# A change to a kernel

A Trainium2 kernel in raw Bass. Each change is traced through the code before it is run; then its result is given, and at the end why.

## The inputs

The reference program's inputs, by name, type and shape:

~~~text
L0_attn_hidden_states: float32 [4, 512, 128]
L0_attn_attention_mask: int32 [4, 512]
L0_attn_Wk: float32 [128, 128]
L0_attn_bk: float32 [128]
L0_attn_Wka: float32 [128, 128]
L0_attn_bka: float32 [128]
L0_attn_Wv: float32 [128, 128]
L0_attn_bv: float32 [128]
L0_attn_gamma: float32 [128]
L0_attn_beta: float32 [128]
L0_ffn_weights: float32 [128, 128]
L0_ffn_scale: float32 [128]
L0_ffn_bias: float32 [128]
L1_attn_Wq: float32 [4, 128, 128]
L1_attn_bq: float32 [4, 128]
L1_attn_Wk: float32 [4, 128, 128]
L1_attn_bk: float32 [4, 128]
L1_attn_Wv: float32 [4, 128, 128]
L1_attn_bv: float32 [4, 128]
L1_attn_Wo: float32 [4, 128, 128]
L1_attn_bo: float32 [4, 128]
L1_attn_W1: float32 [4, 128, 512]
L1_attn_b1: float32 [4, 512]
L1_attn_W2: float32 [4, 512, 128]
L1_attn_b2: float32 [4, 128]
L1_attn_g1: float32 [4, 128]
L1_attn_be1: float32 [4, 128]
L1_attn_g2: float32 [4, 128]
L1_attn_be2: float32 [4, 128]
L1_attn_gf: float32 [128]
L1_attn_bef: float32 [128]
L1_ffn_gate_w: float32 [128, 8]
L1_ffn_w1: float32 [8, 128, 512]
L1_ffn_w2: float32 [8, 512, 128]
~~~

## The kernel

This version passes the check below. Parts that the changes do not touch are left out, as marked.

~~~python
import concourse.bass as bass
from concourse import mybir
from contextlib import ExitStack
D = 128
B = 4
S = 512
NT = S // 128
L = 4
FF = 512
NF = FF // 128
HEADS = 16
HD = D // HEADS
Q4 = 4
C = 32
NC = S // C
E = 8
CAP = 2 * S // E
LN_EPS = 1e-5
ATT_EPS = 1e-6
MAX_VAL = 100.0
UNITS = L * B
PARTS = 3
RING = 8
LN_EXP = "natural_log_exp_and_others"
def build(nc, a, out):
# ... lines 26 to 28 left out
    ALU = mybir.AluOpType
    ACT = mybir.ActivationFunctionType
    AX = mybir.AxisListType
    ctx = ExitStack()
    with ctx:
        def sb(name, shape, dt=f32):
            return ctx.enter_context(nc.sbuf_tensor(name, shape, dt))
        def pb(name):
            return ctx.enter_context(nc.psum_tensor(name, [128, 512], f32))
        def sem(name):
            return ctx.enter_context(nc.semaphore(name))
# ... lines 40 to 49 left out
        ln_eps = sb("ln_eps", [128, NT])
        minus_half = sb("minus_half", [128, NT])
        w0 = sb("w0", [128, 4, 128])
        w0_sign = sb("w0_sign", [128, 128])
        cols0 = sb("cols0", [128, 5])
        bka_s = sb("bka_s", [128, 1])
        rows0 = sb("rows0", [128, 5, 128])
        w_qkv = sb("w_qkv", [128, 3, 128])
        w_o = sb("w_o", [128, 128])
        w_1 = sb("w_1", [128, FF])
# ... lines 60 to 71 left out
        xT = sb("xT", [128, B, S])
        res = sb("res", [128, B, NT, 128])
        x2 = sb("x2", [128, B, NT, 128])
# ... lines 75 to 100 left out
        hidden = sb("hidden", [128, NF, S])
# ... lines 102 to 111 left out
        bn0 = sb("bn0", [128, B, NT, 6])
        mv0 = sb("mv0", [128, B, NT, 2])
        lv0 = sb("lv0", [128, B, NT])
        rs0 = sb("rs0", [128, B, NT])
        logits_max = sb("logits_max", [128, B * NT])
        gate_e = sb("gate_e", [128, B, NT, E])
        gate_sum = sb("gate_sum", [128, B * NT])
        gate_inv = sb("gate_inv", [128, B * NT])
# ... lines 120 to 128 left out
        x_in = probs[:, :, :].rearrange("p (b t) d -> p b t d", b=B)
        z0 = state_blk[:, :, :].rearrange("p (b t) d -> p b t d", b=B)
        hT = keys_g[:, :, :, :].rearrange("p (b n) g c -> p b (n g c)", b=B)
        keys0 = hidden
        vals0 = we_1[:, 0:4, :]
        ka0 = we_1[:, 4:8, :]
        cum0 = we_2[:, 0:4, :, :].rearrange("p a f d -> p a (f d)")
        kw0 = we_2[:, 4:8, :, :].rearrange("p a f d -> p a (f d)")
        def flat_bf(t, dims):
            return t.rearrange(dims).bitcast(bf16)
# ... lines 139 to 159 left out
        banks = [bank_q, bank_k, bank_tm, bank_tr, bank_kv, bank_s[0], bank_s[1], bank_o]
        def tiles(bank):
            return bank[:, :].rearrange("p (t d) -> p t d", d=128)
        def over_tiles(row):
            return row.unsqueeze(1).broadcast_to([128, NT, 128])
        ld_x = [sem(f"ld_x{b}") for b in range(B)]
        ld_w0 = sem("ld_w0")
        ld_c0 = sem("ld_c0")
        ld_r0 = sem("ld_r0")
# ... lines 169 to 179 left out
        d_bn = sem("d_bn")
        d_mv = sem("d_mv")
        d_lv = sem("d_lv")
        d_rs = sem("d_rs")
        d_z = sem("d_z")
        p_a = sem("p_a")
        a_hT = sem("a_hT")
        a_key = sem("a_key")
        v_val = sem("v_val")
        v_bka = sem("v_bka")
        v_sgn = sem("v_sgn")
        a_ka = sem("a_ka")
        a_ew = sem("a_ew")
        v_cum = sem("v_cum")
        a_lc = sem("a_lc")
        v_t = sem("v_t")
        a_kw = sem("a_kw")
        g_pk = sem("g_pk")
        v_pool = sem("v_pool")
        g_prod = sem("g_prod")
        v_y = sem("v_y")
        a_x1T = sem("a_x1T")
        v_sc = sem("v_sc")
        g_bi = sem("g_bi")
        v_cl = sem("v_cl")
        pe_q = sem("pe_q")
        pe_k = sem("pe_k")
# ... lines 207 to 230 left out
        s_xT = sem("s_xT")
# ... lines 232 to 257 left out
        s_res = sem("s_res")
# ... lines 259 to 262 left out
        f_bn = sem("f_bn")
        f_mv = sem("f_mv")
        f_lv = sem("f_lv")
        f_ve = sem("f_ve")
        f_rs = sem("f_rs")
        f_z = sem("f_z")
        f_g = sem("f_g")
        f_b = sem("f_b")
# ... lines 271 to 298 left out
        pe_sc = sem("pe_sc")
        m_sc = sem("m_sc")
        block = ctx.enter_context(nc.Block())
        def unit(l, b):
            return l * B + b
        def of_unit(u):
            return u // B, u % B
# ... lines 306 to 312 left out
            dst = values_g[32 * g:32 * g + 32, :, :, :, :].rearrange("p (t r) j g d -> p t r j g d", r=4)
            return eng.tensor_copy(dst[:, :, r, :, g, :], src[:, :, :, g, :])
        gate_flat = gate_t[:, :, :].rearrange("p t k -> p (t k)")
        def h_e(e):
            return hidden if e % 2 == 0 else he_b
        he_b = v_blk[:, :, :, :].rearrange("p t c d -> p t (c d)")
        @block.sync
        def _(sp):
            x_v = a["x"].rearrange("b (t p) d -> b p t d", p=128)
            for b in range(B):
                sp.dma_start(x_in[:, b, :, :], x_v[b]).then_inc(ld_x[b], 16)
                if b == 0:
                    sp.dma_start(cols0[:, :], a["cols0"]).then_inc(ld_c0, 16)
                    sp.dma_start(w0[:, :, :], a["w0"].rearrange("n i o -> i n o")).then_inc(ld_w0, 16)
            sp.dma_start(rows0[:, :, :], rows_of(a["rows0"])).then_inc(ld_r0, 16)
            sp.dma_start(gate_w[:, :], a["gate_w"]).then_inc(ld_r0, 16)
            for l in range(L):
                if l:
                    sp.wait_ge(s_v, unit(l, 0))
                    sp.wait_ge(s_ke, unit(l, 0))
                sp.dma_start(w_qkv[:, :, :], a["w_qkv"][l].rearrange("n i o -> i n o")).then_inc(ld_a, 16)
                sp.dma_start(cols_a[:, :], a["cols_a"][l]).then_inc(ld_a, 16)
                sp.dma_start(row_v[:, :], rows_of(a["row_v"][l])).then_inc(ld_a, 16)
                if l:
                    sp.wait_ge(pe_wo, unit(l, 0))
                sp.dma_start(w_o[:, :], a["w_o"][l]).then_inc(ld_o, 16)
                if l:
                    sp.wait_ge(s_h, NF * unit(l, 0))
                    sp.wait_ge(s_sh1, l)
                    sp.wait_ge(s_r1, unit(l, 0))
                sp.dma_start(w_1[:, :], a["w_1"][l]).then_inc(ld_1, 16)
                sp.dma_start(cols_1[:, :], a["cols_1"][l]).then_inc(ld_1, 16)
                sp.dma_start(rows_1[:, :, :], rows_of(a["rows_1"][l])).then_inc(ld_1, 16)
                if l:
                    sp.wait_ge(pe_y2, unit(l, 0))
                sp.dma_start(w_2[:, :, :], a["w_2"][l].rearrange("(f p) d -> p f d", p=128)).then_inc(ld_2, 16)
                if l:
                    sp.wait_ge(s_xT, unit(l + 1, 0))
                    sp.wait_ge(s_res, unit(l + 1, 0))
                sp.dma_start(cols_2[:, :], a["cols_2"][l]).then_inc(ld_2v, 16)
                sp.dma_start(rows_2[:, :, :], rows_of(a["rows_2"][l])).then_inc(ld_2v, 16)
                if l == 0:
                    sp.wait_ge(p_a, 5 * B)
                    sp.dma_start(we_1[:, :, :], a["we_1"].rearrange("e i f -> i e f")).then_inc(ld_e, 16)
                    sp.dma_start(we_2[:, :, :, :],
                                 a["we_2"].rearrange("e (f p) d -> p e f d", p=128)).then_inc(ld_e, 16)
            o_v = out.rearrange("b (t p) d -> b p t d", p=128)
            for n in range(B * NT):
                sp.wait_ge(f_z, NT * B + n + 1)
                sp.dma_start(o_v[n // NT, :, n % NT, :], res[:, n // NT, n % NT, :]).then_inc(st_out, 16)
            sp.wait_ge(st_out, 16 * B * NT)
        @block.tensor
        def _(pe):
            def transpose4(bank, src):
                for t in range(NT):
                    mm = pe.transpose(bank[:, t * 128:(t + 1) * 128], src[:, t, :], ident[:, :])
                return mm
# ... lines 370 to 378 left out
            for b in range(B):
                pe.wait_ge(a_key, b + 1)
                pe.matmul(banks[4 + b][:, :], w0[:, 2, :], keys0[:, b, :], start=True, stop=True)\
                    .then_inc(p_a, 1)
            for b in range(B):
                pe.wait_ge(g_prod, b + 1)
                pe.wait_ge(v_val, b + 1)
                transpose4(banks[b], ka0[:, b].rearrange("p (t d) -> p t d", d=128)).then_inc(p_a, 1)
            for b in range(B):
                pe.wait_ge(d_z, NT * (B + b + 1))
                pe.wait_ge(a_ka, b + 1)
                transpose4(banks[4 + b], res[:, b]).then_inc(p_a, 1)
            pe.wait_ge(v_sgn, 2)
            for b in range(B):
                pe.wait_ge(a_x1T, b + 1)
                for t in range(NT):
                    mm = pe.matmul(banks[b][:, t * 128:(t + 1) * 128], xT[:, b, t * 128:(t + 1) * 128],
                                   w0_sign[:, :], start=True, stop=True)
                mm.then_inc(p_a, 1)
            for b in range(B):
                pe.wait_ge(d_z, NT * (2 * B + b + 1))
                transpose4(banks[4 + b], x2[:, b]).then_inc(p_a, 1)
            def project_queries_keys(l, b):
                u = unit(l, b)
                if b == 0:
                    pe.wait_ge(ld_a, 48 * (l + 1))
                pe.wait_ge(s_xT, u + 1)
                if u:
                    pe.wait_ge(s_aT, u)
                pe.matmul(bank_q[:, :], w_qkv[:, 0, :], xT[:, b, :], start=True, stop=True).then_inc(pe_q, 1)
                if u:
                    pe.wait_ge(s_kl, u)
                pe.matmul(bank_k[:, :], w_qkv[:, 1, :], xT[:, b, :], start=True, stop=True).then_inc(pe_k, 1)
# ... lines 412 to 519 left out
            def attention_to_features(l, b):
                u = unit(l, b)
                pe.wait_ge(s_att, u + 1)
                pe.wait_ge(s_ql, u + 1)
                transpose4(bank_q, att).then_inc(pe_aT, 1)
# ... lines 525 to 536 left out
                    mm = pe.matmul(bank_o[:, t * 128:(t + 1) * 128], attT[:, t * 128:(t + 1) * 128],
                                   w_o[:, :], start=True, stop=True)
                mm.then_inc(pe_wo, 1)
            pe.wait_ge(g_bi, B)
            pe.wait_ge(s_xT, B)
            pe.wait_ge(c_wide, 5)
            for u in range(UNITS + 1):
# ... lines 544 to 660 left out
                    expert_down(e - 1)
                if e >= 2:
                    scatter(e - 2)
        @block.scalar
        def _(act):
            def rstd(mv, lv, rs, ready, count, s_lv, s_rs, n):
                act.wait_ge(ready, count)
                act.activation(lv, mv, ACT.Ln, bias=ln_eps[:, 0:1]).then_inc(s_lv, 1)
                act.wait_ge(s_lv, n)
                act.activation(rs, lv, ACT.Exp, scale=-0.5).then_inc(s_rs, 1)
            act.preload_act_table_set(LN_EXP)
            act.wait_ge(c_set, 1)
            for b in range(B):
                rstd(mv0[:, b, :, 1], lv0[:, b, :], rs0[:, b, :], d_mv, NT * (b + 1), d_lv, d_rs, b + 1)
            act.wait_ge(ld_c0, 16)
            for b in range(B):
                act.wait_ge(p_a, b + 1)
                act.activation(hT[:, b], banks[b][:, :], ACT.Identity, bias=cols0[:, 1:2],
                               scale=cols0[:, 0:1]).then_inc(a_hT, 1)
            for b in range(B):
                act.wait_ge(p_a, B + 2 * b + 1)
                act.activation(keys0[:, b, :], banks[4 + b][:, :], ACT.Identity, bias=cols0[:, 2:3])\
                    .then_inc(a_key, 1)
# ... lines 684 to 690 left out
            for b in range(B):
                act.wait_ge(v_cum, b + 1)
                act.activation(cum0[:, b], cum0[:, b], ACT.Ln).then_inc(a_lc, 1)
            for b in range(B):
                act.wait_ge(v_t, b + 1)
                act.activation(kw0[:, b], ka0[:, b], ACT.Exp).then_inc(a_kw, 1)
            for b in range(B):
                rstd(mv0[:, b, :, 1], lv0[:, b, :], rs0[:, b, :], d_mv, NT * (B + b + 1), d_lv, d_rs, B + b + 1)
            for b in range(B):
                act.wait_ge(p_a, 5 * B + b + 1)
                act.activation(xT[:, b, :], banks[4 + b][:, :], ACT.Copy).then_inc(a_x1T, 1)
            for b in range(B):
                rstd(mv0[:, b, :, 1], lv0[:, b, :], rs0[:, b, :], d_mv, NT * (2 * B + b + 1), d_lv, d_rs,
                     2 * B + b + 1)
            for b in range(B):
                act.wait_ge(p_a, 7 * B + b + 1)
                act.activation(xT[:, b, :], banks[4 + b][:, :], ACT.Copy).then_inc(s_xT, 1)
            def norm1(l, b):
                m = unit(l, b)
                rstd(mv1[:, :, 1], lv1[:, :], rs1[:, :], s_mv1, NT * (m + 1), s_lv1, s_rs1, m + 1)
# ... lines 711 to 741 left out
            def attention_to_features(l, b):
                act.wait_ge(pe_aT, unit(l, b) + 1)
                act.activation(attT[:, :], bank_q[:, :], ACT.Copy).then_inc(s_aT, 1)
            def norm2(l, b):
                m = unit(l, b)
                rstd(mv2[:, :, 1], lv2[:, :], rs2[:, :], s_mv2, NT * (m + 1), s_lv2, s_rs2, m + 1)
            def norm2_to_features(l, b):
                m = unit(l, b)
                if b == 0:
                    act.wait_ge(ld_2v, 32 * (l + 1))
                act.wait_ge(pe_z2T, m + 1)
                act.activation(xT[:, b, :], bank_tr[:, :], ACT.Identity, bias=cols_2[:, 1:2],
                               scale=cols_2[:, 0:1]).then_inc(s_xT, 1)
# ... lines 755 to 776 left out
                    attention_to_features(*now)
                if 2 <= u < UNITS - B + 2:
                    norm2_to_features(*old)
            for b in range(B):
                act.wait_ge(pe_x3, b + 1)
                act.activation(xT[:, b, :], banks[b % 2][:, :], ACT.Copy).then_inc(a_x3, 1)
            act.wait_ge(m_gate, 2)
            act.activation(gate_e[:, :, :, :], gate_e[:, :, :, :], ACT.Exp).then_inc(a_gate, 1)
            for b in range(B + 1):
                if b == B:
                    act.wait_ge(m_gate, 5)
                    act.activation(gate_parts[:, 0, :], gate_flat, ACT.Copy).then_inc(a_xh, 1)
                else:
                    act.wait_ge(f_z, NT * (b + 1))
# ... lines 791 to 810 left out
                    act.activation(h_e(e)[:, f, :], banks[4 + n % 2][:, :], ACT.Gelu).then_inc(a_u, 1)
            act.preload_act_table_set(LN_EXP)
            for b in range(B):
                act.wait_ge(f_mv, NT * (2 * B + b + 1))
                act.activation(lv0[:, b, :], mv0[:, b, :, 1], ACT.Ln, bias=ln_eps[:, 0:1]).then_inc(f_lv, 1)
                act.wait_ge(f_lv, b + 1)
                act.activation(rs0[:, b, :], lv0[:, b, :], ACT.Exp, scale=-0.5).then_inc(f_rs, 1)
        @block.vector
        def _(dve):
            def stats(src, bn, mv, s_bn, s_mv, n):
                for t in range(NT):
                    dve.bn_stats(bn[:, t, :], src[:, t, :]).then_inc(s_bn, 1)
                for t in range(NT):
                    dve.wait_ge(s_bn, NT * (n - 1) + t + 1)
                    dve.bn_aggr(mv[:, t, :], bn[:, t, :]).then_inc(s_mv, 1)
            def normalise(dst, src, mv, rs, s_rs, s_z, n):
                dve.wait_ge(s_rs, n)
                for t in range(NT):
                    dve.tensor_scalar(dst[:, t, :], src[:, t, :], mv[:, t, 0:1], rs[:, t:t + 1],
                                      ALU.subtract, ALU.mult).then_inc(s_z, 1)
            for b in range(B):
                dve.wait_ge(ld_x[b], 16)
                stats(x_in[:, b], bn0[:, b], mv0[:, b], d_bn, d_mv, b + 1)
            for b in range(B):
                normalise(z0[:, b], x_in[:, b], mv0[:, b], rs0[:, b], d_rs, d_z, b + 1)
            dve.wait_ge(ld_c0, 16)
            dve.tensor_scalar(bka_s[:, :], cols0[:, 4:5], float(D) ** -0.5, None, ALU.mult).then_inc(v_bka, 1)
            dve.wait_ge(ld_w0, 16)
            dve.tensor_scalar(w0_sign[:, :], w0[:, 3, :], 0.0, 2.0, ALU.is_ge, ALU.mult).then_inc(v_sgn, 1)
            dve.wait_ge(v_sgn, 1)
            dve.tensor_scalar(w0_sign[:, :], w0_sign[:, :], -1.0, None, ALU.add).then_inc(v_sgn, 1)
# ... lines 842 to 850 left out
            for b in range(B):
                dve.wait_ge(a_lc, b + 1)
                dve.tensor_tensor(ka0[:, b], ka0[:, b], cum0[:, b], ALU.subtract).then_inc(v_t, 1)
            for b in range(B):
                dve.wait_ge(g_pk, b + 1)
                dve.tensor_tensor_scan(cum0[:, b], one_row, kw0[:, b], 0.0, ALU.mult, ALU.add)\
                    .then_inc(v_pool, 1)
            for b in range(B):
                dve.wait_ge(p_a, 4 * B + b + 1)
                dve.tensor_tensor(x_in[:, b, :, :], tiles(banks[b]), x_in[:, b, :, :], ALU.add).then_inc(v_y, 1)
                dve.wait_ge(v_y, b + 1)
                stats(x_in[:, b], bn0[:, b], mv0[:, b], d_bn, d_mv, B + b + 1)
            for b in range(B):
                normalise(res[:, b], x_in[:, b], mv0[:, b], rs0[:, b], d_rs, d_z, B + b + 1)
            dve.wait_ge(ld_r0, 32)
            for b in range(B):
                dve.wait_ge(p_a, 6 * B + b + 1)
                dve.tensor_tensor(x_in[:, b, :, :], tiles(banks[b]), over_tiles(rows0[:, 0, :]), ALU.mult)\
                    .then_inc(v_sc, 1)
            for b in range(B):
                dve.wait_ge(g_bi, b + 1)
                dve.tensor_scalar(x_in[:, b, :, :], x_in[:, b, :, :], -MAX_VAL, MAX_VAL, ALU.max, ALU.min)\
                    .then_inc(v_cl, 1)
                dve.wait_ge(v_cl, b + 1)
                dve.tensor_tensor(x_in[:, b, :, :], x_in[:, b, :, :], res[:, b, :, :], ALU.add)\
                    .then_inc(v_y, 1)
                dve.wait_ge(v_y, B + b + 1)
                stats(x_in[:, b], bn0[:, b], mv0[:, b], d_bn, d_mv, 2 * B + b + 1)
            for b in range(B):
                normalise(x2[:, b], x_in[:, b], mv0[:, b], rs0[:, b], d_rs, d_z, 2 * B + b + 1)
            def norm1(l, b):
                m = unit(l, b)
                dve.wait_ge(pe_wo, m + 1)
                dve.wait_ge(s_res, m + 1)
                dve.tensor_tensor(y1[:, :, :], tiles(bank_o), res[:, b, :, :], ALU.add).then_inc(s_y1, 1)
                dve.wait_ge(s_y1, m + 1)
                stats(y1, bn1, mv1, s_bn1, s_mv1, m + 1)
                if m:
                    dve.wait_ge(s_r1m, m)
                normalise(z1, y1, mv1, rs1, s_rs1, s_z1, m + 1)
# ... lines 891 to 958 left out
            def norm2(l, b):
                m = unit(l, b)
                if m:
                    dve.wait_ge(s_res, B + m)
                normalise(z2, y2, mv2, rs2, s_rs2, s_z2, m + 1)
# ... lines 964 to 974 left out
                                  bank_o[:, :].rearrange("p (n e) -> p n e", e=HD),
                                  inv_den[:, :].unsqueeze(2).broadcast_to([128, NT * HEADS, HD]), ALU.mult)\
                    .then_inc(s_att, 1)
            def final_stats(b):
                dve.wait_ge(s_res, UNITS + b + 1)
                stats(res[:, b], bn0[:, b], mv0[:, b], f_bn, f_mv, 2 * b + 1)
            def final_sum(b):
                for t in range(NT):
                    dve.wait_ge(f_mv, 4 * 2 * b + t + 1)
                    dve.scalar_tensor_tensor(out=res[:, b, t, :], in0=res[:, b, t, :], scalar=mv0[:, b, t, 0:1],
                                             in1=rows0[:, 3, :], op0=ALU.subtract, op1=ALU.mult).then_inc(f_g, 1)
                dve.wait_ge(f_rs, 2 * b + 1)
                dve.wait_ge(f_b, b + 1)
                for t in range(NT):
                    dve.wait_ge(f_g, NT * b + t + 1)
                    dve.scalar_tensor_tensor(out=res[:, b, t, :], in0=res[:, b, t, :], scalar=rs0[:, b, t:t + 1],
                                             in1=x2[:, b, t, :], op0=ALU.mult, op1=ALU.add).then_inc(f_y, 1)
                dve.wait_ge(f_y, NT * (b + 1))
                stats(res[:, b], bn0[:, b], mv0[:, b], f_bn, f_mv, 2 * b + 2)
            def final_norm(b):
                dve.wait_ge(f_rs, 2 * b + 2)
                for t in range(NT):
                    dve.tensor_scalar(x2[:, b, t, :], res[:, b, t, :], mv0[:, b, t, 0:1], rs0[:, b, t:t + 1],
                                      ALU.subtract, ALU.mult).then_inc(f_z, 1)
            for u in range(UNITS + 2):
                now, before, old = of_unit(u), of_unit(u - 1), of_unit(u - 2)
# ... lines 1001 to 1016 left out
                if u == UNITS:
                    final_stats(0)
                    final_sum(0)
                    final_stats(1)
                    final_norm(0)
                    final_sum(1)
                if u >= 2:
                    norm2(*old)
                if u == UNITS:
                    final_norm(1)
            final_stats(2)
            final_sum(2)
            final_stats(3)
            final_norm(2)
            final_sum(3)
            final_norm(3)
            logits = banks[4][:, 0:B * NT * E].rearrange("p (n e) -> p n e", e=E)
            gate_n = gate_e[:, :, :, :].rearrange("p b t e -> p (b t) e")
# ... lines 1035 to 1087 left out
            for e in range(E):
# ... lines 1089 to 1101 left out
                dve.wait_ge(m_ym, e + 1)
                dve.tensor_tensor(parts[:, 2], y_rest[:, :, :], parts[:, 1], ALU.subtract).then_inc(m_yl, 1)
                if e + 1 < E:
                    dve.wait_ge(m_yl, e + 1)
            for b in range(B + 1):
                if b < B:
                    dve.wait_ge(pe_sc, B * (E - 1) + b + 1)
                    dve.tensor_tensor(res[:, b, :, :], tiles(banks[b]), x2[:, b, :, :], ALU.add).then_inc(m_sc, 1)
                    dve.wait_ge(m_sc, b + 1)
                    stats(res[:, b], bn0[:, b], mv0[:, b], f_bn, f_mv, 2 * B + b + 1)
                if b:
                    c = b - 1
                    dve.wait_ge(f_rs, 2 * B + c + 1)
                    for t in range(NT):
                        dve.tensor_scalar(res[:, c, t, :], res[:, c, t, :], mv0[:, c, t, 0:1], rs0[:, c, t:t + 1],
                                          ALU.subtract, ALU.mult).then_inc(f_z, 1)
        @block.gpsimd
        def _(pool):
            pool.memset(ln_eps[:, :], LN_EPS).then_inc(c_set, 1)
            pool.memset(ones[:, :], 1.0).then_inc(c_set, 1)
            pool.memset(minus_half[:, :], -0.5).then_inc(c_set, 1)
# ... lines 1123 to 1155 left out
            pool.memset(v_blk[:, :, :, :], 0.0).then_inc(c_wide, 1)
            pool.wait_ge(p_a, B)
            pool.wait_ge(c_sel, 20)
            pool.memset(state_blk[:, :, :], 0.0).then_inc(c_wide, 1)
            for b in range(B):
                pool.wait_ge(a_kw, b + 1)
                pool.tensor_tensor(kw0[:, b], kw0[:, b], keys0[:, b, :], ALU.mult).then_inc(g_pk, 1)
            for b in range(B):
                pool.wait_ge(v_pool, b + 1)
                pool.wait_ge(v_val, b + 1)
                pool.tensor_tensor(ka0[:, b], cum0[:, b], vals0[:, b, :], ALU.mult).then_inc(g_prod, 1)
            pool.wait_ge(ld_r0, 32)
            for b in range(B):
                pool.wait_ge(v_sc, b + 1)
                pool.tensor_tensor(x_in[:, b], x_in[:, b], over_tiles(rows0[:, 1, :]), ALU.add).then_inc(g_bi, 1)
            for b in range(B):
                pool.wait_ge(d_z, NT * (2 * B + b + 1))
                pool.tensor_tensor(res[:, b], x2[:, b], over_tiles(rows0[:, 2, :]), ALU.add).then_inc(s_res, 1)
            def residual1(l, b):
                m = unit(l, b)
                if m + 1 < UNITS:
                    pool.wait_ge(s_vg, 8 * (m + 2))
                if b == 0:
                    pool.wait_ge(ld_1, 48 * (l + 1))
                    pool.tensor_tensor(shift_1[:, :], rows_1[:, 1, :], rows_1[:, 2, :], ALU.add).then_inc(s_sh1, 1)
                pool.wait_ge(s_z1, NT * (m + 1))
                if m:
                    pool.wait_ge(s_y2, m)
                pool.tensor_tensor(res1[:, :, :], z1[:, :, :], over_tiles(rows_1[:, 0, :]), ALU.mult)\
                    .then_inc(s_r1m, 1)
                pool.wait_ge(s_r1m, m + 1)
                pool.wait_ge(s_sh1, l + 1)
                pool.tensor_tensor(res1[:, :, :], res1[:, :, :], over_tiles(shift_1[:, :]), ALU.add)\
                    .then_inc(s_r1, 1)
            def weigh_key_sums(l, b):
                u = unit(l, b)
                pool.wait_ge(s_ks, u + 1)
                pool.wait_ge(s_q, u + 1)
                pool.wait_ge(s_vg, 8 * (u + 1))
                pool.tensor_tensor(qk_sum[:, :], qT[:, :], k_sum[:, :], ALU.mult).then_inc(s_qk, 1)
# ... lines 1196 to 1202 left out
            def residual2(l, b):
# ... lines 1204 to 1211 left out
                pool.wait_ge(s_sh2, l + 1)
                pool.tensor_tensor(res[:, b], res[:, b], over_tiles(shift_2[:, :]), ALU.add).then_inc(s_res, 1)
            def final_rstd(n):
                b = n // 2
                pool.wait_ge(f_mv, NT * (n + 1))
                pool.tensor_tensor(lv0[:, b, :], mv0[:, b, :, 1], ln_eps[:, :], ALU.add).then_inc(f_ve, 1)
                pool.wait_ge(f_ve, n + 1)
                pool.tensor_tensor(rs0[:, b, :], lv0[:, b, :], minus_half[:, :], ALU.pow).then_inc(f_rs, 1)
            for u in range(UNITS + 2):
                if u < UNITS:
                    spread_first_values(*of_unit(u))
                    weigh_key_sums(*of_unit(u))
                if u < B:
                    pool.wait_ge(s_xT, u + 1)
                    pool.tensor_tensor(x2[:, u], x2[:, u], over_tiles(rows0[:, 4, :]), ALU.add).then_inc(f_b, 1)
                if 1 <= u <= UNITS:
                    residual1(*of_unit(u - 1))
                if u == UNITS:
                    for n in range(4):
                        final_rstd(n)
                if u >= 2:
                    residual2(*of_unit(u - 2))
            for n in range(4, 2 * B):
                final_rstd(n)
            for b in range(B + 1):
                pool.wait_ge(a_xh, b + 1)
                if b == B:
                    pool.tensor_tensor(gate_rest[:, :], gate_flat, gate_parts[:, 0, :], ALU.subtract).then_inc(g_xr, 1)
                else:
                    pool.tensor_tensor(x_rest[:, b], x2[:, b], x_parts[0][:, b], ALU.subtract).then_inc(g_xr, 1)
# ... lines 1242 to 1250 left out
def kernel(**inputs):
# ... lines 1252 to 1256 left out
    at = {k[8:]: v for k, v in x.items() if k.startswith("L1_attn_")}
    l0 = {k[8:]: v for k, v in x.items() if k.startswith("L0_attn_")}
    b1 = at["b1"].reshape(L, NF, 128).transpose(0, 2, 1)
    no_bias = np.zeros_like(at["bo"][:1])
    packed = {
        "x": l0["hidden_states"],
        "cols0": np.stack([l0["gamma"], l0["beta"], l0["bk"], l0["bv"], l0["bka"]], axis=1),
        "w0": np.stack([l0["Wk"].T, l0["Wv"].T, l0["Wka"].T, x["L0_ffn_weights"].T]),
        "rows0": np.stack([x["L0_ffn_scale"], x["L0_ffn_bias"], at["bo"][0], at["gf"], at["bef"]]),
        "w_qkv": np.stack([at["Wq"], at["Wk"], at["Wv"]], axis=1),
        "cols_a": np.stack([at["bq"], at["bk"]], axis=2),
        "row_v": at["bv"],
# ... lines 1269 to 1281 left out
    for name, v in packed.items():
        v = np.ascontiguousarray(v)
        arrays[f"in_{name}"] = v
        args[name] = nc.dram_tensor(f"in_{name}", v.shape, mb.dt.from_np(v.dtype), kind="ExternalInput").ap()
    out = nc.dram_tensor("out", (B, S, D), mb.dt.float32, kind="ExternalOutput").ap()
# ... lines 1287 to 1290 left out
~~~

## The check

Each version is built for the chip and then run in the instruction-level simulator with its race detector on. The run must end, and the outputs must be finite and agree with the reference within bounds. A version can fail by a data race, a semaphore race, a deadlock, NaN or inf, wrong values, a read of memory that it has not written, or a refusal by the build. The simulator fills memory that was never written with NaN and refuses most reads of bytes that still belong to an earlier tile. The race detector takes semaphore waits and drains, with what follows from them, as order. Queue order serves between TensorE's matmuls and transposes, except in the row-tile case below; on another engine it does not order a compute instruction's write after an earlier compute instruction's read, whatever the distance. It also counts as data races, when nothing orders them, two engines on one PSUM bank and 32-partition quadrant, reads included; two matmuls from different row tiles of one tiling mode into one bank and quadrant; and two Pool instructions in which different Q7 cores both read or both write the same 16 partitions, the cores being counted from each operand's start partition. A wait on an engine's compute instruction covers its earlier compute instructions. Most reads of SBUF or PSUM bytes last written under another tensor's name are refused, padding included.

## Change 1, to the kernel above

~~~diff
--- before.py
+++ after.py
@@ -51,9 +51,9 @@
         minus_half = sb("minus_half", [128, NT])
         w0 = sb("w0", [128, 4, 128])
         w0_sign = sb("w0_sign", [128, 128])
-        cols0 = sb("cols0", [128, 5])
+        cols0 = sb("cols0", [128, 7])
         bka_s = sb("bka_s", [128, 1])
-        rows0 = sb("rows0", [128, 5, 128])
+        rows0 = sb("rows0", [128, 3, 128])
         w_qkv = sb("w_qkv", [128, 3, 128])
         w_o = sb("w_o", [128, 128])
         w_1 = sb("w_1", [128, FF])
@@ -113,6 +113,7 @@
         mv0 = sb("mv0", [128, B, NT, 2])
         lv0 = sb("lv0", [128, B, NT])
         rs0 = sb("rs0", [128, B, NT])
+        shift0 = sb("shift0", [128, B, NT])
         logits_max = sb("logits_max", [128, B * NT])
         gate_e = sb("gate_e", [128, B, NT, E])
         gate_sum = sb("gate_sum", [128, B * NT])
@@ -130,6 +131,7 @@
         z0 = state_blk[:, :, :].rearrange("p (b t) d -> p b t d", b=B)
         hT = keys_g[:, :, :, :].rearrange("p (b n) g c -> p b (n g c)", b=B)
         keys0 = hidden
+        ffn0 = hidden
         vals0 = we_1[:, 0:4, :]
         ka0 = we_1[:, 4:8, :]
         cum0 = we_2[:, 0:4, :, :].rearrange("p a f d -> p a (f d)")
@@ -183,7 +185,13 @@
         d_rs = sem("d_rs")
         d_z = sem("d_z")
         p_a = sem("p_a")
+        d_nm = sem("d_nm")
+        p_x1 = sem("p_x1")
+        p_ff = sem("p_ff")
+        p_fT = sem("p_fT")
+        p_x2 = sem("p_x2")
         a_hT = sem("a_hT")
+        a_ff = sem("a_ff")
         a_key = sem("a_key")
         v_val = sem("v_val")
         v_bka = sem("v_bka")
@@ -194,13 +202,11 @@
         a_lc = sem("a_lc")
         v_t = sem("v_t")
         a_kw = sem("a_kw")
-        g_pk = sem("g_pk")
+        v_pk = sem("v_pk")
         v_pool = sem("v_pool")
         g_prod = sem("g_prod")
         v_y = sem("v_y")
         a_x1T = sem("a_x1T")
-        v_sc = sem("v_sc")
-        g_bi = sem("g_bi")
         v_cl = sem("v_cl")
         pe_q = sem("pe_q")
         pe_k = sem("pe_k")
@@ -264,6 +270,9 @@
         f_mv = sem("f_mv")
         f_lv = sem("f_lv")
         f_ve = sem("f_ve")
+        f_ra = sem("f_ra")
+        f_nm = sem("f_nm")
+        f_za = sem("f_za")
         f_rs = sem("f_rs")
         f_z = sem("f_z")
         f_g = sem("f_g")
@@ -313,10 +322,14 @@
             dst = values_g[32 * g:32 * g + 32, :, :, :, :].rearrange("p (t r) j g d -> p t r j g d", r=4)
             return eng.tensor_copy(dst[:, :, r, :, g, :], src[:, :, :, g, :])
         gate_flat = gate_t[:, :, :].rearrange("p t k -> p (t k)")
+        final_order = [(0, 0), (0, 1), (1, 0), (2, 0), (1, 1), (3, 0), (2, 1), (3, 1)]
+        by_pool = 3
+        def final_no(b, k):
+            return final_order.index((b, k))
         def h_e(e):
             return hidden if e % 2 == 0 else he_b
         he_b = v_blk[:, :, :, :].rearrange("p t c d -> p t (c d)")
-        @block.sync
+        block.sync
         def _(sp):
             x_v = a["x"].rearrange("b (t p) d -> b p t d", p=128)
             for b in range(B):
@@ -358,10 +371,13 @@
                                  a["we_2"].rearrange("e (f p) d -> p e f d", p=128)).then_inc(ld_e, 16)
             o_v = out.rearrange("b (t p) d -> b p t d", p=128)
             for n in range(B * NT):
-                sp.wait_ge(f_z, NT * B + n + 1)
+                if n < (B - 1) * NT:
+                    sp.wait_ge(f_za, n + 1)
+                else:
+                    sp.wait_ge(f_z, NT * B + n - (B - 1) * NT + 1)
                 sp.dma_start(o_v[n // NT, :, n % NT, :], res[:, n // NT, n % NT, :]).then_inc(st_out, 16)
             sp.wait_ge(st_out, 16 * B * NT)
-        @block.tensor
+        block.tensor
         def _(pe):
             def transpose4(bank, src):
                 for t in range(NT):
@@ -384,20 +400,22 @@
                 pe.wait_ge(g_prod, b + 1)
                 pe.wait_ge(v_val, b + 1)
                 transpose4(banks[b], ka0[:, b].rearrange("p (t d) -> p t d", d=128)).then_inc(p_a, 1)
-            for b in range(B):
-                pe.wait_ge(d_z, NT * (B + b + 1))
-                pe.wait_ge(a_ka, b + 1)
-                transpose4(banks[4 + b], res[:, b]).then_inc(p_a, 1)
             pe.wait_ge(v_sgn, 2)
-            for b in range(B):
-                pe.wait_ge(a_x1T, b + 1)
-                for t in range(NT):
-                    mm = pe.matmul(banks[b][:, t * 128:(t + 1) * 128], xT[:, b, t * 128:(t + 1) * 128],
-                                   w0_sign[:, :], start=True, stop=True)
-                mm.then_inc(p_a, 1)
+            for b in range(B + 1):
+                if b < B:
+                    pe.wait_ge(d_z, NT * (B + b + 1))
+                    pe.wait_ge(a_ka, b + 1)
+                    transpose4(banks[4 + b], res[:, b]).then_inc(p_x1, 1)
+                if b:
+                    pe.wait_ge(a_x1T, b)
+                    pe.matmul(banks[b - 1][:, :], w0_sign[:, :], xT[:, b - 1, :], start=True, stop=True)\
+                        .then_inc(p_ff, 1)
+            for b in range(B):
+                pe.wait_ge(v_cl, b + 1)
+                transpose4(banks[4 + b], ffn0[:, b].rearrange("p (t d) -> p t d", d=128)).then_inc(p_fT, 1)
             for b in range(B):
                 pe.wait_ge(d_z, NT * (2 * B + b + 1))
-                transpose4(banks[4 + b], x2[:, b]).then_inc(p_a, 1)
+                transpose4(banks[b], x2[:, b]).then_inc(p_x2, 1)
             def project_queries_keys(l, b):
                 u = unit(l, b)
                 if b == 0:
@@ -537,7 +555,7 @@
                     mm = pe.matmul(bank_o[:, t * 128:(t + 1) * 128], attT[:, t * 128:(t + 1) * 128],
                                    w_o[:, :], start=True, stop=True)
                 mm.then_inc(pe_wo, 1)
-            pe.wait_ge(g_bi, B)
+            pe.wait_ge(v_y, 2 * B)
             pe.wait_ge(s_xT, B)
             pe.wait_ge(c_wide, 5)
             for u in range(UNITS + 1):
@@ -661,7 +679,7 @@
                     expert_down(e - 1)
                 if e >= 2:
                     scatter(e - 2)
-        @block.scalar
+        block.scalar
         def _(act):
             def rstd(mv, lv, rs, ready, count, s_lv, s_rs, n):
                 act.wait_ge(ready, count)
@@ -670,13 +688,37 @@
                 act.activation(rs, lv, ACT.Exp, scale=-0.5).then_inc(s_rs, 1)
             act.preload_act_table_set(LN_EXP)
             act.wait_ge(c_set, 1)
-            for b in range(B):
-                rstd(mv0[:, b, :, 1], lv0[:, b, :], rs0[:, b, :], d_mv, NT * (b + 1), d_lv, d_rs, b + 1)
-            act.wait_ge(ld_c0, 16)
-            for b in range(B):
+            def norm0(k, dst, src, then, *more):
+                for i in range(B + 1 + len((then,) + more)):
+                    if i < B:
+                        rstd(mv0[:, i, :, 1], lv0[:, i, :], rs0[:, i, :], d_mv, NT * (k * B + i + 1), d_lv, d_rs,
+                             k * B + i + 1)
+                    if 0 <= i - 1 < B:
+                        b = i - 1
+                        act.wait_ge(d_nm, k * B + b + 1)
+                        for t in range(NT):
+                            act.activation(dst[:, b, t, :], src[:, b, t, :], ACT.Identity,
+                                           bias=shift0[:, b, t:t + 1], scale=rs0[:, b, t:t + 1]).then_inc(d_z, 1)
+                    for j, step in enumerate((then,) + more):
+                        if 0 <= i - 2 - j < B:
+                            step(i - 2 - j)
+            def hidden_to_features(b):
+                if b == 0:
+                    act.wait_ge(ld_c0, 16)
                 act.wait_ge(p_a, b + 1)
                 act.activation(hT[:, b], banks[b][:, :], ACT.Identity, bias=cols0[:, 1:2],
                                scale=cols0[:, 0:1]).then_inc(a_hT, 1)
+            def x1_to_features(b):
+                act.wait_ge(p_x1, b + 1)
+                act.activation(xT[:, b, :], banks[4 + b][:, :], ACT.Copy).then_inc(a_x1T, 1)
+            def ffn_scale(b):
+                act.wait_ge(p_ff, b + 1)
+                act.activation(ffn0[:, b, :], banks[b][:, :], ACT.Identity, bias=cols0[:, 6:7],
+                               scale=cols0[:, 5:6]).then_inc(a_ff, 1)
+            def x2_to_features(b):
+                act.wait_ge(p_x2, b + 1)
+                act.activation(xT[:, b, :], banks[b][:, :], ACT.Copy).then_inc(s_xT, 1)
+            norm0(0, z0, x_in, hidden_to_features)
             for b in range(B):
                 act.wait_ge(p_a, B + 2 * b + 1)
                 act.activation(keys0[:, b, :], banks[4 + b][:, :], ACT.Identity, bias=cols0[:, 2:3])\
@@ -694,17 +736,8 @@
             for b in range(B):
                 act.wait_ge(v_t, b + 1)
                 act.activation(kw0[:, b], ka0[:, b], ACT.Exp).then_inc(a_kw, 1)
-            for b in range(B):
-                rstd(mv0[:, b, :, 1], lv0[:, b, :], rs0[:, b, :], d_mv, NT * (B + b + 1), d_lv, d_rs, B + b + 1)
-            for b in range(B):
-                act.wait_ge(p_a, 5 * B + b + 1)
-                act.activation(xT[:, b, :], banks[4 + b][:, :], ACT.Copy).then_inc(a_x1T, 1)
-            for b in range(B):
-                rstd(mv0[:, b, :, 1], lv0[:, b, :], rs0[:, b, :], d_mv, NT * (2 * B + b + 1), d_lv, d_rs,
-                     2 * B + b + 1)
-            for b in range(B):
-                act.wait_ge(p_a, 7 * B + b + 1)
-                act.activation(xT[:, b, :], banks[4 + b][:, :], ACT.Copy).then_inc(s_xT, 1)
+            norm0(1, res, x_in, x1_to_features, ffn_scale)
+            norm0(2, x2, x_in, x2_to_features)
             def norm1(l, b):
                 m = unit(l, b)
                 rstd(mv1[:, :, 1], lv1[:, :], rs1[:, :], s_mv1, NT * (m + 1), s_lv1, s_rs1, m + 1)
@@ -777,9 +810,20 @@
                     attention_to_features(*now)
                 if 2 <= u < UNITS - B + 2:
                     norm2_to_features(*old)
-            for b in range(B):
+            def final_rstd(n, b):
+                act.wait_ge(f_mv, NT * (n + 1))
+                act.activation(lv0[:, b, :], mv0[:, b, :, 1], ACT.Ln, bias=ln_eps[:, 0:1]).then_inc(f_lv, 1)
+                act.wait_ge(f_lv, n - by_pool + 1)
+                act.activation(rs0[:, b, :], lv0[:, b, :], ACT.Exp, scale=-0.5).then_inc(f_ra, 1)
+            def x3_to_features(b):
                 act.wait_ge(pe_x3, b + 1)
                 act.activation(xT[:, b, :], banks[b % 2][:, :], ACT.Copy).then_inc(a_x3, 1)
+            for n in range(by_pool, 2 * B):
+                final_rstd(n, final_order[n][0])
+                if n >= 2 * B - 2:
+                    x3_to_features(n - (2 * B - 2))
+            x3_to_features(2)
+            x3_to_features(3)
             act.wait_ge(m_gate, 2)
             act.activation(gate_e[:, :, :, :], gate_e[:, :, :, :], ACT.Exp).then_inc(a_gate, 1)
             for b in range(B + 1):
@@ -811,11 +855,13 @@
                     act.activation(h_e(e)[:, f, :], banks[4 + n % 2][:, :], ACT.Gelu).then_inc(a_u, 1)
             act.preload_act_table_set(LN_EXP)
             for b in range(B):
-                act.wait_ge(f_mv, NT * (2 * B + b + 1))
-                act.activation(lv0[:, b, :], mv0[:, b, :, 1], ACT.Ln, bias=ln_eps[:, 0:1]).then_inc(f_lv, 1)
-                act.wait_ge(f_lv, b + 1)
-                act.activation(rs0[:, b, :], lv0[:, b, :], ACT.Exp, scale=-0.5).then_inc(f_rs, 1)
-        @block.vector
+                final_rstd(2 * B + b, b)
+                if b < B - 1:
+                    act.wait_ge(f_nm, b + 1)
+                    for t in range(NT):
+                        act.activation(res[:, b, t, :], res[:, b, t, :], ACT.Identity,
+                                       bias=shift0[:, b, t:t + 1], scale=rs0[:, b, t:t + 1]).then_inc(f_za, 1)
+        block.vector
         def _(dve):
             def stats(src, bn, mv, s_bn, s_mv, n):
                 for t in range(NT):
@@ -828,11 +874,18 @@
                 for t in range(NT):
                     dve.tensor_scalar(dst[:, t, :], src[:, t, :], mv[:, t, 0:1], rs[:, t:t + 1],
                                       ALU.subtract, ALU.mult).then_inc(s_z, 1)
-            for b in range(B):
-                dve.wait_ge(ld_x[b], 16)
-                stats(x_in[:, b], bn0[:, b], mv0[:, b], d_bn, d_mv, b + 1)
-            for b in range(B):
-                normalise(z0[:, b], x_in[:, b], mv0[:, b], rs0[:, b], d_rs, d_z, b + 1)
+            def shift(b, n):
+                dve.wait_ge(d_rs, n)
+                if n > B:
+                    dve.wait_ge(d_z, NT * (n - B))
+                dve.scalar_tensor_tensor(out=shift0[:, b, :], in0=mv0[:, b, :, 0], scalar=-1.0,
+                                         in1=rs0[:, b, :], op0=ALU.mult, op1=ALU.mult).then_inc(d_nm, 1)
+            for b in range(B + 1):
+                if b < B:
+                    dve.wait_ge(ld_x[b], 16)
+                    stats(x_in[:, b], bn0[:, b], mv0[:, b], d_bn, d_mv, b + 1)
+                if b:
+                    shift(b - 1, b)
             dve.wait_ge(ld_c0, 16)
             dve.tensor_scalar(bka_s[:, :], cols0[:, 4:5], float(D) ** -0.5, None, ALU.mult).then_inc(v_bka, 1)
             dve.wait_ge(ld_w0, 16)
@@ -852,32 +905,33 @@
                 dve.wait_ge(a_lc, b + 1)
                 dve.tensor_tensor(ka0[:, b], ka0[:, b], cum0[:, b], ALU.subtract).then_inc(v_t, 1)
             for b in range(B):
-                dve.wait_ge(g_pk, b + 1)
+                dve.wait_ge(a_kw, b + 1)
+                dve.tensor_tensor(kw0[:, b], kw0[:, b], keys0[:, b, :], ALU.mult).then_inc(v_pk, 1)
+                dve.wait_ge(v_pk, b + 1)
                 dve.tensor_tensor_scan(cum0[:, b], one_row, kw0[:, b], 0.0, ALU.mult, ALU.add)\
                     .then_inc(v_pool, 1)
-            for b in range(B):
-                dve.wait_ge(p_a, 4 * B + b + 1)
-                dve.tensor_tensor(x_in[:, b, :, :], tiles(banks[b]), x_in[:, b, :, :], ALU.add).then_inc(v_y, 1)
-                dve.wait_ge(v_y, b + 1)
-                stats(x_in[:, b], bn0[:, b], mv0[:, b], d_bn, d_mv, B + b + 1)
-            for b in range(B):
-                normalise(res[:, b], x_in[:, b], mv0[:, b], rs0[:, b], d_rs, d_z, B + b + 1)
-            dve.wait_ge(ld_r0, 32)
-            for b in range(B):
-                dve.wait_ge(p_a, 6 * B + b + 1)
-                dve.tensor_tensor(x_in[:, b, :, :], tiles(banks[b]), over_tiles(rows0[:, 0, :]), ALU.mult)\
-                    .then_inc(v_sc, 1)
-            for b in range(B):
-                dve.wait_ge(g_bi, b + 1)
-                dve.tensor_scalar(x_in[:, b, :, :], x_in[:, b, :, :], -MAX_VAL, MAX_VAL, ALU.max, ALU.min)\
+            for b in range(B + 1):
+                if b < B:
+                    dve.wait_ge(p_a, 4 * B + b + 1)
+                    dve.tensor_tensor(x_in[:, b, :, :], tiles(banks[b]), x_in[:, b, :, :], ALU.add)\
+                        .then_inc(v_y, 1)
+                    dve.wait_ge(v_y, b + 1)
+                    stats(x_in[:, b], bn0[:, b], mv0[:, b], d_bn, d_mv, B + b + 1)
+                if b:
+                    shift(b - 1, B + b)
+            for b in range(B):
+                dve.wait_ge(a_ff, b + 1)
+                dve.tensor_scalar(ffn0[:, b, :], ffn0[:, b, :], -MAX_VAL, MAX_VAL, ALU.max, ALU.min)\
                     .then_inc(v_cl, 1)
-                dve.wait_ge(v_cl, b + 1)
-                dve.tensor_tensor(x_in[:, b, :, :], x_in[:, b, :, :], res[:, b, :, :], ALU.add)\
-                    .then_inc(v_y, 1)
-                dve.wait_ge(v_y, B + b + 1)
-                stats(x_in[:, b], bn0[:, b], mv0[:, b], d_bn, d_mv, 2 * B + b + 1)
-            for b in range(B):
-                normalise(x2[:, b], x_in[:, b], mv0[:, b], rs0[:, b], d_rs, d_z, 2 * B + b + 1)
+            for b in range(B + 1):
+                if b < B:
+                    dve.wait_ge(p_fT, b + 1)
+                    dve.tensor_tensor(x_in[:, b, :, :], tiles(banks[4 + b]), res[:, b, :, :], ALU.add)\
+                        .then_inc(v_y, 1)
+                    dve.wait_ge(v_y, B + b + 1)
+                    stats(x_in[:, b], bn0[:, b], mv0[:, b], d_bn, d_mv, 2 * B + b + 1)
+                if b:
+                    shift(b - 1, 2 * B + b)
             def norm1(l, b):
                 m = unit(l, b)
                 dve.wait_ge(pe_wo, m + 1)
@@ -975,24 +1029,29 @@
                                   bank_o[:, :].rearrange("p (n e) -> p n e", e=HD),
                                   inv_den[:, :].unsqueeze(2).broadcast_to([128, NT * HEADS, HD]), ALU.mult)\
                     .then_inc(s_att, 1)
+            def wait_final_rstd(n):
+                if n < by_pool:
+                    dve.wait_ge(f_rs, n + 1)
+                else:
+                    dve.wait_ge(f_ra, n - by_pool + 1)
             def final_stats(b):
                 dve.wait_ge(s_res, UNITS + b + 1)
-                stats(res[:, b], bn0[:, b], mv0[:, b], f_bn, f_mv, 2 * b + 1)
+                stats(res[:, b], bn0[:, b], mv0[:, b], f_bn, f_mv, final_no(b, 0) + 1)
             def final_sum(b):
                 for t in range(NT):
-                    dve.wait_ge(f_mv, 4 * 2 * b + t + 1)
+                    dve.wait_ge(f_mv, NT * final_no(b, 0) + t + 1)
                     dve.scalar_tensor_tensor(out=res[:, b, t, :], in0=res[:, b, t, :], scalar=mv0[:, b, t, 0:1],
-                                             in1=rows0[:, 3, :], op0=ALU.subtract, op1=ALU.mult).then_inc(f_g, 1)
-                dve.wait_ge(f_rs, 2 * b + 1)
+                                             in1=rows0[:, 1, :], op0=ALU.subtract, op1=ALU.mult).then_inc(f_g, 1)
+                wait_final_rstd(final_no(b, 0))
                 dve.wait_ge(f_b, b + 1)
                 for t in range(NT):
                     dve.wait_ge(f_g, NT * b + t + 1)
                     dve.scalar_tensor_tensor(out=res[:, b, t, :], in0=res[:, b, t, :], scalar=rs0[:, b, t:t + 1],
                                              in1=x2[:, b, t, :], op0=ALU.mult, op1=ALU.add).then_inc(f_y, 1)
                 dve.wait_ge(f_y, NT * (b + 1))
-                stats(res[:, b], bn0[:, b], mv0[:, b], f_bn, f_mv, 2 * b + 2)
+                stats(res[:, b], bn0[:, b], mv0[:, b], f_bn, f_mv, final_no(b, 1) + 1)
             def final_norm(b):
-                dve.wait_ge(f_rs, 2 * b + 2)
+                wait_final_rstd(final_no(b, 1))
                 for t in range(NT):
                     dve.tensor_scalar(x2[:, b, t, :], res[:, b, t, :], mv0[:, b, t, 0:1], rs0[:, b, t:t + 1],
                                       ALU.subtract, ALU.mult).then_inc(f_z, 1)
@@ -1019,16 +1078,16 @@
                     final_sum(0)
                     final_stats(1)
                     final_norm(0)
-                    final_sum(1)
+                if u == UNITS + 1:
+                    final_stats(2)
                 if u >= 2:
                     norm2(*old)
-                if u == UNITS:
-                    final_norm(1)
-            final_stats(2)
+            final_sum(1)
+            final_stats(3)
             final_sum(2)
-            final_stats(3)
+            final_norm(1)
+            final_sum(3)
             final_norm(2)
-            final_sum(3)
             final_norm(3)
             logits = banks[4][:, 0:B * NT * E].rearrange("p (n e) -> p n e", e=E)
             gate_n = gate_e[:, :, :, :].rearrange("p b t e -> p (b t) e")
@@ -1103,19 +1162,21 @@
                 dve.tensor_tensor(parts[:, 2], y_rest[:, :, :], parts[:, 1], ALU.subtract).then_inc(m_yl, 1)
                 if e + 1 < E:
                     dve.wait_ge(m_yl, e + 1)
-            for b in range(B + 1):
-                if b < B:
-                    dve.wait_ge(pe_sc, B * (E - 1) + b + 1)
-                    dve.tensor_tensor(res[:, b, :, :], tiles(banks[b]), x2[:, b, :, :], ALU.add).then_inc(m_sc, 1)
-                    dve.wait_ge(m_sc, b + 1)
-                    stats(res[:, b], bn0[:, b], mv0[:, b], f_bn, f_mv, 2 * B + b + 1)
+            for b in range(B):
+                dve.wait_ge(pe_sc, B * (E - 1) + b + 1)
+                dve.tensor_tensor(res[:, b, :, :], tiles(banks[b]), x2[:, b, :, :], ALU.add).then_inc(m_sc, 1)
+                dve.wait_ge(m_sc, b + 1)
+                stats(res[:, b], bn0[:, b], mv0[:, b], f_bn, f_mv, 2 * B + b + 1)
                 if b:
-                    c = b - 1
-                    dve.wait_ge(f_rs, 2 * B + c + 1)
-                    for t in range(NT):
-                        dve.tensor_scalar(res[:, c, t, :], res[:, c, t, :], mv0[:, c, t, 0:1], rs0[:, c, t:t + 1],
-                                          ALU.subtract, ALU.mult).then_inc(f_z, 1)
-        @block.gpsimd
+                    wait_final_rstd(2 * B + b - 1)
+                    dve.scalar_tensor_tensor(out=shift0[:, b - 1, :], in0=mv0[:, b - 1, :, 0], scalar=-1.0,
+                                             in1=rs0[:, b - 1, :], op0=ALU.mult, op1=ALU.mult).then_inc(f_nm, 1)
+            b = B - 1
+            wait_final_rstd(2 * B + b)
+            for t in range(NT):
+                dve.tensor_scalar(res[:, b, t, :], res[:, b, t, :], mv0[:, b, t, 0:1], rs0[:, b, t:t + 1],
+                                  ALU.subtract, ALU.mult).then_inc(f_z, 1)
+        block.gpsimd
         def _(pool):
             pool.memset(ln_eps[:, :], LN_EPS).then_inc(c_set, 1)
             pool.memset(ones[:, :], 1.0).then_inc(c_set, 1)
@@ -1158,19 +1219,13 @@
             pool.wait_ge(c_sel, 20)
             pool.memset(state_blk[:, :, :], 0.0).then_inc(c_wide, 1)
             for b in range(B):
-                pool.wait_ge(a_kw, b + 1)
-                pool.tensor_tensor(kw0[:, b], kw0[:, b], keys0[:, b, :], ALU.mult).then_inc(g_pk, 1)
-            for b in range(B):
                 pool.wait_ge(v_pool, b + 1)
                 pool.wait_ge(v_val, b + 1)
                 pool.tensor_tensor(ka0[:, b], cum0[:, b], vals0[:, b, :], ALU.mult).then_inc(g_prod, 1)
             pool.wait_ge(ld_r0, 32)
             for b in range(B):
-                pool.wait_ge(v_sc, b + 1)
-                pool.tensor_tensor(x_in[:, b], x_in[:, b], over_tiles(rows0[:, 1, :]), ALU.add).then_inc(g_bi, 1)
-            for b in range(B):
                 pool.wait_ge(d_z, NT * (2 * B + b + 1))
-                pool.tensor_tensor(res[:, b], x2[:, b], over_tiles(rows0[:, 2, :]), ALU.add).then_inc(s_res, 1)
+                pool.tensor_tensor(res[:, b], x2[:, b], over_tiles(rows0[:, 0, :]), ALU.add).then_inc(s_res, 1)
             def residual1(l, b):
                 m = unit(l, b)
                 if m + 1 < UNITS:
@@ -1212,7 +1267,7 @@
                 pool.wait_ge(s_sh2, l + 1)
                 pool.tensor_tensor(res[:, b], res[:, b], over_tiles(shift_2[:, :]), ALU.add).then_inc(s_res, 1)
             def final_rstd(n):
-                b = n // 2
+                b = final_order[n][0]
                 pool.wait_ge(f_mv, NT * (n + 1))
                 pool.tensor_tensor(lv0[:, b, :], mv0[:, b, :, 1], ln_eps[:, :], ALU.add).then_inc(f_ve, 1)
                 pool.wait_ge(f_ve, n + 1)
@@ -1223,16 +1278,14 @@
                     weigh_key_sums(*of_unit(u))
                 if u < B:
                     pool.wait_ge(s_xT, u + 1)
-                    pool.tensor_tensor(x2[:, u], x2[:, u], over_tiles(rows0[:, 4, :]), ALU.add).then_inc(f_b, 1)
+                    pool.tensor_tensor(x2[:, u], x2[:, u], over_tiles(rows0[:, 2, :]), ALU.add).then_inc(f_b, 1)
                 if 1 <= u <= UNITS:
                     residual1(*of_unit(u - 1))
                 if u == UNITS:
-                    for n in range(4):
+                    for n in range(by_pool):
                         final_rstd(n)
                 if u >= 2:
                     residual2(*of_unit(u - 2))
-            for n in range(4, 2 * B):
-                final_rstd(n)
             for b in range(B + 1):
                 pool.wait_ge(a_xh, b + 1)
                 if b == B:
@@ -1260,9 +1313,10 @@
     no_bias = np.zeros_like(at["bo"][:1])
     packed = {
         "x": l0["hidden_states"],
-        "cols0": np.stack([l0["gamma"], l0["beta"], l0["bk"], l0["bv"], l0["bka"]], axis=1),
+        "cols0": np.stack([l0["gamma"], l0["beta"], l0["bk"], l0["bv"], l0["bka"],
+                           x["L0_ffn_scale"], x["L0_ffn_bias"]], axis=1),
         "w0": np.stack([l0["Wk"].T, l0["Wv"].T, l0["Wka"].T, x["L0_ffn_weights"].T]),
-        "rows0": np.stack([x["L0_ffn_scale"], x["L0_ffn_bias"], at["bo"][0], at["gf"], at["bef"]]),
+        "rows0": np.stack([at["bo"][0], at["gf"], at["bef"]]),
         "w_qkv": np.stack([at["Wq"], at["Wk"], at["Wv"]], axis=1),
         "cols_a": np.stack([at["bq"], at["bk"]], axis=2),
         "row_v": at["bv"],
~~~

### Trace

1. Hunks, in the diff's order.
   - `cols0` becomes [128, 7] and `rows0` [128, 3, 128]. `shift0` [128, B, NT] is new, and `ffn0 = hidden` is an alias.
   - New semaphores are `d_nm, p_x1, p_ff, p_fT, p_x2, a_ff, v_pk, f_ra, f_nm, f_za`. Removed ones are `g_pk, v_sc, g_bi`.
   - `final_order`, `by_pool = 3` and `final_no` are added.
   - `@block.sync` becomes `block.sync`, and the output store waits change.
   - `@block.tensor` becomes `block.tensor`. The first-layer transposes and matmul are reordered over banks 0-7, and `pe.wait_ge(v_y, 2 * B)` replaces `g_bi`.
   - `@block.scalar` becomes `block.scalar`. `norm0` and its steps are added, and so is ACT's `final_rstd`.
   - `@block.vector` becomes `block.vector`. `shift`, the `kw0` product, the clamp on `ffn0` and the final order change.
   - `@block.gpsimd` becomes `block.gpsimd`. The product and bias loops go, and the `rows0` indices move.
   - `cols0` and `rows0` are packed anew.

2. Semaphore `p_a`. The PE groups that still count on it add up to 5B: B waited by `hidden_to_features`, 2B plus B up to the `w0[:, 2, :]` matmuls, and B for the `ka0` transposes. SP waits `sp.wait_ge(p_a, 5 * B)` and DVE waits `4 * B + b + 1`, at most 5B. Waits above 5B are all gone, replaced by `p_x1`, `p_ff`, `p_fT` and `p_x2`. Counts reach their waits.

3. First-layer banks. Could the `p_ff` matmul into `banks[b - 1]` meet DVE's read for `v_y`?
   - For b = 1, PE waits `a_x1T` 1, which follows `p_x1` 1, which follows `d_z` NT*(B+1).
   - That `d_z` follows `d_nm`, which comes from a `shift` after `v_y` 1. The read is over.
   - The `p_fT` transpose into `banks[4 + b]` waits `v_cl`, after `a_ff`, which ACT issues after its `a_x1T` read of the same bank.
   - The `p_x2` transpose into `banks[b]` waits `d_z` NT*(2B+b+1), a later ACT increment than the `ffn_scale` read. No overlap.

4. `ffn0` bytes. These are `hidden`, under one tensor name with `keys0`. ACT writes slice b after `p_ff`. DVE's last `keys0` reads (`v_pk`) come before `v_pool`, `g_prod`, the `ka0` transposes, `v_y` and then `p_x1`. PE's `keys0` matmul for the same b is earlier in that chain. Nothing reads a slice before it is written.

5. `shift0`. `shift` for n = B+1 waits `d_z` NT*1, ACT's last use of slice 0 in the previous pass. For n = 3B it waits `d_z` NT*2B. `res` and `x_in` reuse is covered too: DVE rewrites `x_in[:, b]` after `p_fT` b+1, downstream of `d_z` NT*(B+b+1). Operand forms are ordinary: [P, 1] bias and scale on ACT, and SBUF inputs on DVE, all starting at partition 0, so the two-input quadrant hazard of the Trainium skill's VectorE page does not arise.

6. Final order. DVE issues stats as (0,0), (0,1), (1,0) at u = UNITS, (2,0) at u = UNITS+1, then (1,1), (3,0), (2,1), (3,1). That equals `final_order`.
   - `by_pool` takes n = 0..2 on `f_rs`, and ACT takes n = 3..11 on `f_ra`, n = 3 giving count 1.
   - `final_stats(2)` waits `s_res` UNITS+3, that is unit UNITS-2, which Pool's `residual2` supplies at u = UNITS from DVE's `norm2` of that trip.
   - Pool's n = 2 there needs (1,0), which waits `s_res` UNITS+2 from the trip before. No cycle appears in the printed lines.

7. Output stores. `f_za` reaches 12 for n = 0..11. For n = 12 the wait is `f_z` 16 + 0 + 1 = 17, the first increment after the 16 of `final_norm`. For n = 15 it is 20, the last. ACT overwrites `res[:, b]` only after `f_nm` b+1, issued behind DVE's stats waits. Counts agree.

8. Packing. `cols0` has seven entries, with scale at 5 and bias at 6, as `ffn_scale` reads. `rows0` has bo, gf and bef at 0, 1, 2, as `residual`, `final_sum` and the `f_b` add index them. The indices agree.

9. The five engine headers remain. The old form is `@block.sync` above `def _(sp):`, a decorator that hands the function to the block. The new form is
   `block.sync`
   `def _(sp):`
   Is the function still handed over? `block.sync` on its own line is an expression whose value is thrown away. The `def` below it then only binds the name `_`. The same holds for `block.tensor`, `block.scalar`, `block.vector` and `block.gpsimd`, so `_` is rebound five times.

10. Does any printed line call `_` or register it otherwise? `block = ctx.enter_context(nc.Block())` stands above, and no printed line after a body uses `_`. The documented pattern of an engine body is the decorated one. The bodies are therefore never entered: no `dma_start`, no matmul, no `wait_ge` and no `then_inc` inside them is issued. Lines 1242 to 1250 are left out and cannot be checked, but they precede `def kernel` and the diff does not alter them.

11. What then runs? With every body absent none of their waits exists, so none of these can deadlock, and none of their accesses exists to race. Tensors are still allocated, and the build has nothing in the bodies to refuse. `out` is declared as `ExternalOutput`, and its only printed writer is `sp.dma_start(o_v[n // NT, :, n % NT, :], res[...])`, inside the body that is never called. Its 4 x 512 x 128 floats stay as the simulator left them. Memory never written is filled with NaN, so the finiteness test on `out` meets NaN.

12. Could it be met under another heading? A refused read of unwritten memory needs an instruction that reads, and none is issued from the bodies; the check itself reads the output as values. A build complaint about an unwritten output or an empty block cannot be shown from the lines. Finite wrong values would need `out` to start as zeros, against the stated fill.

13. Weighing. The scheduling changes in steps 2 to 8 hold together where the lines are printed; the closest of them, the `p_ff` matmul onto `banks[b - 1]`, is closed by `pe.wait_ge(a_x1T, b)`. The loss of the five decorators is certain on every schedule and comes before all else. The forecast is that the kernel does no work and the output is expected to hold NaN. The many real edits around it show a version meant to compute, not a stub.

Verdict before the run: it produces NaN or inf (chance of passing: 10 in 100).

### Result

The version produced NaN or inf.

~~~text
output 0 (4, 512, 128): relative error nan (under 2e-2 is asked for); farthest at (0, 0, 0): nan for 4.363406658172607; 262144 of 262144 elements are not finite
~~~

## Trying a fix

Steps 9 to 11 found this fault: `262144 of 262144 elements are not finite` is the whole (4, 512, 128) `out`, never stored. All five engine bodies need their `@` back; registering them at the headers restores every instruction and leaves the new schedule intact.

~~~diff
--- before.py
+++ after.py
@@ -330,5 +330,5 @@
             return hidden if e % 2 == 0 else he_b
         he_b = v_blk[:, :, :, :].rearrange("p t c d -> p t (c d)")
-        block.sync
+        @block.sync
         def _(sp):
             x_v = a["x"].rearrange("b (t p) d -> b p t d", p=128)
@@ -378,5 +378,5 @@
                 sp.dma_start(o_v[n // NT, :, n % NT, :], res[:, n // NT, n % NT, :]).then_inc(st_out, 16)
             sp.wait_ge(st_out, 16 * B * NT)
-        block.tensor
+        @block.tensor
         def _(pe):
             def transpose4(bank, src):
@@ -680,5 +680,5 @@
                 if e >= 2:
                     scatter(e - 2)
-        block.scalar
+        @block.scalar
         def _(act):
             def rstd(mv, lv, rs, ready, count, s_lv, s_rs, n):
@@ -862,5 +862,5 @@
                         act.activation(res[:, b, t, :], res[:, b, t, :], ACT.Identity,
                                        bias=shift0[:, b, t:t + 1], scale=rs0[:, b, t:t + 1]).then_inc(f_za, 1)
-        block.vector
+        @block.vector
         def _(dve):
             def stats(src, bn, mv, s_bn, s_mv, n):
@@ -1177,5 +1177,5 @@
                 dve.tensor_scalar(res[:, b, t, :], res[:, b, t, :], mv0[:, b, t, 0:1], rs0[:, b, t:t + 1],
                                   ALU.subtract, ALU.mult).then_inc(f_z, 1)
-        block.gpsimd
+        @block.gpsimd
         def _(pool):
             pool.memset(ln_eps[:, :], LN_EPS).then_inc(c_set, 1)
~~~

With the decorators back, each body is handed to the block and SP stores all 16 tiles of `out`. The risk is that the new schedule now runs for the first time: the `f_rs`/`f_ra` split, the reuse of `banks` and `ffn0`, and left-out lines that may still rely on old counts. The printed counts and reuse orders agree, so a pass is likely. Chance of passing: 88 in 100.

The patched version passed the check.

The pass confirms that the missing decorators were the fault and shows no second fault behind them; the patched version was not run on a chip. The patch cures the fault: all five bodies are handed to the block again. It adds no wait and takes back only the five header edits; the rest of the change stays. The five hunks were tried only together, so the need for each one rests on the code.

## Why change 1 failed

The deciding rule is ordinary Python decorator meaning, read from the code: a `def` that stands under `@block.<engine>` is passed to the block, one under the bare expression `block.<engine>` is not, and only a body that the block receives has its instructions emitted. The check's statement of the NaN fill decides what shows. Before the change the same five decorators protected these lines.

A run on a chip would fail as well: the program holds none of these instructions, so no result would reach `out`. What `out` would hold there is not run.

The trace in hindsight. The forecast was right, and by the real cause. Step 9 decided it, with "an expression whose value is thrown away", and step 11 carried it to the unwritten `out`.

One count is false. Step 9 says "`_` is rebound five times"; five `def _` lines bind it five times, which is one binding and four rebindings. Step 8 also names a `residual`; the printed line that reads `rows0[:, 0, :]` stands in Pool's first loop that increments `s_res`, under no such name, and the indices agree all the same.

Step 2's total of 5B rests partly on left-out lines, among them those just before the `a_key` loop in the tensor body. Step 10 left open the lines before `def kernel`; the result shows that no store reached `out`. The patched version, which differs only in the decorators, bears out steps 2 to 8 as far as its run goes.

To carry over. When a large edit touches the headers of engine bodies, check that each body is still handed to the block, by its `@block.<engine>` decorator or by an equivalent call; without either the function is defined but none of its instructions is emitted.
